# A change to a kernel

A Trainium2 kernel in raw Bass for eight cores. Each change is traced through the code before it is run; then its result is given, and at the end why.

## The inputs

From the reference program:

~~~python
kernel_name = 'mk_recurrent_d1_jaxref_1024_a2216e'
def setup_inputs(seed: int = 0):
    np.random.seed(seed)
    _w = jnp.asarray
    def _L0_attn_setup():
        import jax, jax.numpy as jnp
        import numpy as np
        import math
        from functools import partial
        N_HEAD = 16
        CHUNK = 64
        key = jax.random.key(seed)
        ks = jax.random.split(key, 5)
        B, T, D = (4, 4096, 1024)
        s = 0.02
        return {'x': jax.random.normal(ks[0], (B, T, D), jnp.float32), 'Wq': jax.random.normal(ks[1], (D, D), jnp.float32) * s, 'Wk': jax.random.normal(ks[2], (D, D), jnp.float32) * s, 'Wv': jax.random.normal(ks[3], (D, D), jnp.float32) * s, 'Wo': jax.random.normal(ks[4], (D, D), jnp.float32) * s, 'alpha_raw': jnp.zeros((1, N_HEAD, 1, 1), jnp.float32), 'beta_raw': jnp.zeros((1, N_HEAD, 1, 1), jnp.float32)}
    _L0_attn_in = _L0_attn_setup()
    def _L0_ffn_setup():
        import math
        import jax, jax.numpy as jnp
        import numpy as np
        B, T, D = (4, 4096, 1024)
        H = 16
        HD = D // H
        CAP = int(4096 * 0.125)
        DFF = int(D * 4 * 2 / 3)
        EPS = 1e-06
        def rmsnorm(x, g):
            return x * jax.lax.rsqrt(jnp.mean(x * x, axis=-1, keepdims=True) + EPS) * g
        key = jax.random.key(seed)
        ks = jax.random.split(key, 9)
        s = lambda k, shape: jax.random.normal(k, shape, jnp.float32) * 0.02
        return {'x': jax.random.normal(ks[0], (B, T, D), jnp.float32), 'w_router': s(ks[1], (D,)), 'W_qkv': s(ks[2], (3 * D, D)), 'W_out': s(ks[3], (D, D)), 'g1': jnp.ones((D,), jnp.float32), 'g2': jnp.ones((D,), jnp.float32), 'W1': s(ks[4], (DFF, D)), 'W2': s(ks[5], (DFF, D)), 'W3': s(ks[6], (D, DFF))}
    _L0_ffn_in = _L0_ffn_setup()
    _d = {
        "L0_attn_x": _L0_attn_in["x"],
        "L0_attn_Wq": _L0_attn_in["Wq"],
        "L0_attn_Wk": _L0_attn_in["Wk"],
        "L0_attn_Wv": _L0_attn_in["Wv"],
        "L0_attn_Wo": _L0_attn_in["Wo"],
        "L0_attn_alpha_raw": _L0_attn_in["alpha_raw"],
        "L0_attn_beta_raw": _L0_attn_in["beta_raw"],
        "L0_ffn_w_router": _L0_ffn_in["w_router"],
        "L0_ffn_W_qkv": _L0_ffn_in["W_qkv"],
        "L0_ffn_W_out": _L0_ffn_in["W_out"],
        "L0_ffn_g1": _L0_ffn_in["g1"],
        "L0_ffn_g2": _L0_ffn_in["g2"],
        "L0_ffn_W1": _L0_ffn_in["W1"],
        "L0_ffn_W2": _L0_ffn_in["W2"],
        "L0_ffn_W3": _L0_ffn_in["W3"],
    }
    _x0 = _d["L0_attn_x"]
    _d["L0_attn_x"] = jax.random.normal(jax.random.fold_in(jax.random.key(seed), 1), (16, 2048, 1024), dtype=_x0.dtype)
    del _x0
    return _d
~~~

## The kernel

This version passes the check below. Parts that the changes do not touch are left out, as marked.

~~~python
from contextlib import ExitStack
import numpy as np
import concourse.bass as bass
import concourse.mybir as mybir
from concourse.bass_utils import run_bass_kernel_spmd
from concourse.bass_core_rust import IndirectOffsetOnAxis
F32 = mybir.dt.float32
BF16 = mybir.dt.bfloat16
I32 = mybir.dt.int32
U8 = mybir.dt.uint8
AF = mybir.ActivationFunctionType
ALU = mybir.AluOpType
AX = mybir.AxisListType
NEG = -1e30
DTSZ = {F32: 4, BF16: 2, I32: 4}
class Arena:
    def __init__(self, ap, nbytes):
        self.ap = ap
        self.nbytes = nbytes
        self.off = 0
    def mark(self):
        return self.off
    def reset(self, mark=0):
        self.off = mark
    def al(self, shape, dtype):
        sz = DTSZ[dtype]
        free = 1
        for d in shape[1:]:
            free *= d
        nb = free * sz
        off = (self.off + 127) & ~127
        assert off + nb <= self.nbytes, f"arena overflow: need {nb} at {off}, cap {self.nbytes}"
        self.off = off + nb
        v = self.ap[:, off:off + nb].bitcast(dtype)
        if len(shape) == 3:
            v = v.rearrange("p (a b) -> p a b", a=shape[1])
        elif len(shape) == 4:
            v = v.rearrange("p (a b c) -> p a b c", a=shape[1], b=shape[2])
        if shape[0] < 128:
            v = v[0:shape[0]]
        return v
class Signals:
    def __init__(self, sem):
        self.sem = sem
        self.n = dict.fromkeys(sem, 0)
        self.at = {}
    def restart(self):
        self.n = dict.fromkeys(self.sem, 0)
    def up(self, name, inst, by=1):
        inst.then_inc(self.sem[name], by)
        self.n[name] += by
    def mark(self, label, name):
        self.at[label] = (self.sem[name], self.n[name])
    def of(self, *label):
        return self.at.get(label, (None, 0))
class Counting:
    def __getattr__(self, name):
        return self._call
    def _call(self, *args, **kw):
        return self
SEMS = {
# ... lines 62 to 70 left out
def build_program(cfg):
    T = cfg["T"]
    R = cfg["R"]
    D = 1024
    H = 16
    DH = 64
    C = 64
    NCH = T // C
    NT = T // 128
    CAP = T // 4
    NCAP = CAP // 128
    DFFP = cfg["DFFP"]
    KFF = DFFP // 128
    NF = 4 * (H // 2)
    SLABS = 5
    GROUPS = NCH // 4 + 1
    NP = H // 2
    LV = 6
    WIN = 8
    nc = bass.Bass("TRN2", target_bir_lowering=False, detect_race_conditions=True)
    def ext(name, shape, dt=F32):
        return nc.dram_tensor(name, shape, dt, kind="ExternalInput").ap()
    def internal(name, shape, dt=F32):
        return nc.dram_tensor(name, shape, dt, kind="Internal").ap()
# ... lines 95 to 112 left out
    y_out = nc.dram_tensor("y", [R, T, D], F32, kind="ExternalOutput").ap()
# ... lines 114 to 124 left out
    def sbf(n, s, d=F32):
        return ctx.enter_context(nc.sbuf_tensor(n, s, d))
    with ctx:
# ... lines 128 to 148 left out
        fine_sb = sbf("fine_sb", [128, NT])
        cnt_sb = sbf("cnt_sb", [128, 3, NT])
        rki32 = [sbf(f"rki32_{i}", [128, NT], I32) for i in range(R)]
        idx_sb = [sbf(f"idx_sb{i}", [128, NCAP], I32) for i in range(R)]
        prs_sb = sbf("prs_sb", [128, NCAP, 8])
        pbn_sb = sbf("pbn_sb", [128, NCAP, 2, 6])
        pmv_sb = sbf("pmv_sb", [128, NCAP, 2])
        fst_sb = sbf("fst_sb", [128, NCAP, 4])
        fmax_sb = [sbf(f"fmax_sb{i}", [128, 2]) for i in range(4)]
        fsum_sb = [sbf(f"fsum_sb{i}", [128, 2]) for i in range(4)]
        frec_sb = [sbf(f"frec_sb{i}", [128, 2]) for i in range(4)]
        ARENA_KB = 186
        AR = sbf("AR", [128, ARENA_KB * 1024], U8)
        ar = Arena(AR[:], ARENA_KB * 1024)
        wk_sb = ar.al([128, 8, D], BF16)
        wv_sb = ar.al([128, 8, D], BF16)
        wq_sb = ar.al([128, 8, D], BF16)
        wo_sb = ar.al([128, 8, D], BF16)
        base = ar.mark()
        xnT = [ar.al([128, 8, 512], BF16) for _ in range(3)]
        qT_sb = [ar.al([128, NP, 512], BF16) for _ in range(2)]
        ksq_sb = ar.al([128, NP, C], F32)
        kss_sb = ar.al([128, NP], F32)
        krn_sb = ar.al([128, NP], F32)
        kn_sb = [ar.al([128, NP, C], BF16) for _ in range(2)]
        ka_sb = [ar.al([128, NP, C], BF16) for _ in range(2)]
        kT_sb = [ar.al([128, NP, C], BF16) for _ in range(2)]
        NL_sb = [[ar.al([128, 2, NP, C], BF16) for _ in range(2)] for _ in range(2)]
        U_sb = [ar.al([128, NP, C], BF16) for _ in range(2)]
        v_sb = [ar.al([128, NP, C], BF16) for _ in range(2)]
        vb_sb = [ar.al([128, NP, C], BF16) for _ in range(2)]
        W_sb = ar.al([128, NP, C], BF16)
        Mt_sb = ar.al([128, NP, C], BF16)
        Mn_sb = ar.al([128, NP, C], BF16)
        sm_sb = ar.al([128, NP, C], F32)
        smax_sb = ar.al([128, NP], F32)
        ssum_sb = ar.al([128, NP], F32)
        srec_sb = ar.al([128, NP], F32)
        attn_sb = ar.al([128, NP, C], BF16)
        attnT_sb = ar.al([128, NP, C], BF16)
        coT_sb = [ar.al([128, NP, 128], BF16) for _ in range(2)]
        st_sb = [ar.al([128, D], BF16) for _ in range(2)]
        beside = ar.mark()
        x_t = [ar.al([128, D], F32) for _ in range(4)]
        xnb_t = [ar.al([128, D], BF16) for _ in range(2)]
        prod_t = [ar.al([128, D], BF16) for _ in range(2)]
        diag_t = [ar.al([128, 128], F32) for _ in range(4)]
        sbcast = ar.al([128, T], F32)
        cmp_t = [ar.al([128, T], BF16) for _ in range(2)]
        tie_t = [ar.al([128, 128], BF16) for _ in range(2)]
        ar.reset(beside)
        xe_t = [ar.al([128, D], F32) for _ in range(4)]
        g_t = [ar.al([128, D], F32) for _ in range(4)]
        se_t = [ar.al([128, D], BF16) for _ in range(4)]
        ar.reset(base)
        xsel_sb = ar.al([128, NCAP, D], F32)
        mk_z = ar.mark()
        z_sb = ar.al([128, NCAP, D], F32)
        mk_h = ar.mark()
        h_sb = ar.al([128, NCAP, D], BF16)
        hT_sb = ar.al([128, 8, CAP], BF16)
        mk_wA = ar.mark()
        wA_sb = ar.al([128, 8, D], BF16)
        mk_wB = ar.mark()
        wB_sb = ar.al([128, 8, D], BF16)
        mk_qk = ar.mark()
        qkT_sb = ar.al([128, 16, CAP], BF16)
        ET_sb = [ar.al([128, 2, NCAP, 128], BF16) for _ in range(3)]
        mk_oT = ar.mark()
        oT_sb = ar.al([128, 8, CAP], BF16)
        w12_sb = [ar.al([128, 8, 256], BF16) for _ in range(3)]
# ... lines 220 to 236 left out
        pbW = [ctx.enter_context(nc.psum_tensor(f"pbW{i}", [128, 1024], F32)) for i in range(4)]
        pb = [pbW[i // 2][:, (i % 2) * 512:(i % 2) * 512 + 512] for i in range(8)]
        sem = {n: ctx.enter_context(nc.semaphore("s_" + n)) for ns in SEMS.values() for n in ns}
        sig = Signals(sem)
        of = sig.of
        def barrier(e, who, *key):
            for n in SEMS[who]:
                sig.mark((*key, n), n)
            for n in sem:
                s, value = of(*key, n)
                if value > 0:
                    e.wait_ge(s, value)
        def rows(j):
            return slice(j * 128, (j + 1) * 128)
        def cols(t):
            return slice(t * 512, (t + 1) * 512)
        def half(i):
            return slice(64 * i, 64 * i + 64)
        def toks(n):
            return slice(n * C, n * C + C)
        def blk(bank):
            return bank.rearrange("p (h c) -> p h c", h=NP)
        def over(cols8):
            return cols8.unsqueeze(2).to_broadcast([128, NP, C])
        U_B, S_B = pb[0], pb[1]
        N_B, L_B, NL_B = pb[2], pb[3], pbW[1]
        KB, VB, GB, AB = pb[4], pb[5], pb[6], pb[7]
        def ahead_of(n):
            return (2 * (n - 8), 2 * (n - 8) + 1) if 8 <= n < 16 else ()
        def group(k):
            first = [(0, 2 * k), (0, 2 * k + 1)] if k < NCH // 4 else []
            return first + ([(1, 2 * k - 2), (1, 2 * k - 1)] if k else [])
        SPREAD = (10, 12, 14, 16)
        def selected_at(r, n):
            if r:
                return []
            return {25: [(0, 0)], 26: [(0, 1)], 27: [(0, 2)], 28: [(0, 3)], 31: [(1, 0), (1, 1)]}.get(n, [])
        def load(e, name, out, in_, *label):
            sig.up(name, e.dma_start(out=out, in_=in_), 16)
            sig.mark(label, name)
        def load_x(e, r, j):
            load(e, f"x{j % 4}", x_t[j % 4][:], x_in[r, rows(j), :], "x", r, j)
        def store_xnb(e, r, j):
            e.wait_ge(*of("xnb", r, j))
            load(e, f"xb{j % 2}", xnb_dram[r, rows(j), :], xnb_t[j % 2][:], "xnb stored", r, j)
        def load_window(e, r, w):
            for j in range(4 * w, 4 * w + 4):
                e.wait_ge(*of("xnb stored", r, j))
            if w >= 3:
                e.wait_ge(*of("vproj mm", r, WIN * (w - 2) - 1))
            for kt in range(8):
                sig.up(f"w{w}", e.dma_start(out=xnT[w % 3][:, kt, :], in_=xnb_dram[r, cols(w), rows(kt)],
                                            transpose=True), 16)
            sig.mark(("xnT", r, w), f"w{w}")
        def store_s(e, r, m):
            e.wait_ge(*of("s", r, m, 1))
            load(e, f"st{m % 2}", s_dram[r, rows(m), :], st_sb[m % 2][:], "s stored", r, m)
        def store_selected(e, r, qb):
            e.wait_ge(*of("p h", r, qb))
            load(e, f"xs{qb}", xsel_dram[r, rows(qb), :], x_t[qb][:], "xsel stored", r, qb)
            load(e, f"hs{qb % 2}", hb_dram[r, rows(qb), :], xnb_t[qb % 2][:], "h stored", r, qb)
        def load_index(e, r):
            e.wait_ge(*of("index", r))
            sig.up(f"ix{r}", e.dma_start(out=idx_sb[r][:], in_=idx_dram[r].rearrange("(n p) o -> p (n o)", p=128),
                                         allow_slow_non_contiguous=True), 16)
            sig.mark(("idx", r), f"ix{r}")
        def load_last(e, k):
            for t, (r, m) in enumerate(group(k)):
                if k:
                    store_y(e, k - 1, t) if t == 3 else None
                    if t < len(group(k - 1)):
                        e.wait_ge(*of("y", k - 1, t))
                e.wait_ge(*of("s stored", r, m))
                load(e, f"ex{t}", xe_t[t][:], x_in[r, rows(m), :], "ex", k, t)
                load(e, f"es{t}", se_t[t][:], s_dram[r, rows(m), :], "es", k, t)
        def store_y(e, k, t):
            if t < len(group(k)):
                r, m = group(k)[t]
                e.wait_ge(*of("out", k, t))
                load(e, f"ey{t}", y_out[r, rows(m), :], xe_t[t][:], "y", k, t)
        def ff_slab(e, r, o):
            if o >= SLABS:
                e.wait_ge(*of("w2 mm", r, o - SLABS))
            load(e, f"wf{o % SLABS}", w12_sb[o % SLABS][:], w12b_dram[o], "w12", r, o)
        def ff_begin(e, r):
# ... lines 322 to 326 left out
            for kt in range(8):
                sig.up("hT", e.dma_start(out=hT_sb[:, kt, :], in_=hb_dram[r, :, rows(kt)], transpose=True), 16)
            sig.mark(("f hT", r), "hT")
            if r:
                e.wait_ge(*of("w3 mm", r - 1, 0, NCAP - 1))
# ... lines 332 to 340 left out
        def store_gp(e, r, qb):
            e.wait_ge(*of("silu p", r, qb))
            load(e, "gp", gp_dram[r][rows(qb), :], z_sb[:, qb, :], "gp stored", r)
# ... lines 344 to 435 left out
        def po_done(inst, *label):
            sig.up("po", inst)
            sig.mark(label, "po")
        def scale_kv(e, r, n):
            e.wait_ge(*of("kn", r, n))
            if n >= 2:
                e.wait_ge(*of("W mm", r, n - 2))
            po_done(e.tensor_tensor(ka_sb[n % 2][:], kn_sb[n % 2][:], over(na_sb[:]), ALU.mult), "ka", r, n)
            e.wait_ge(*of("v", r, n))
            if n >= 2:
                e.wait_ge(*of("state mm", r, n - 2))
            po_done(e.tensor_tensor(vb_sb[n % 2][:], v_sb[n % 2][:], over(nb_sb[:]), ALU.mult), "vb", r, n)
        def scale_attn(e, r, n):
            e.wait_ge(*of("s rec", r, n))
            if n:
                e.wait_ge(*of("attnT mm", r, n - 1))
            po_done(e.tensor_tensor(attn_sb[:], sm_sb[:], over(srec_sb[:]), ALU.mult), "attn", r, n)
        def scale_E(e, r, j):
            w = 128 * (j % 4 + 1)
            e.wait_ge(*of("f rec", r, j))
            po_done(e.tensor_tensor(E_sb[j % 4][:, :, 0:w], E_sb[j % 4][:, :, 0:w],
                                    frec_sb[j % 4][:].unsqueeze(2).to_broadcast([128, 2, w]), ALU.mult), "E", r, j)
        def cast_weights(e, piece):
            if piece < 8:
                out, in_ = wqkvb_dram[rows(piece), :], wqkvT_d[rows(piece), :]
            elif piece == 8:
                out, in_ = woutb_dram, woutT_d
            elif piece < 9 + KFF:
                out, in_ = w12b_dram[piece - 9], w12_d[piece - 9]
            else:
                part = slice(256 * (piece - 9 - KFF), 256 * (piece - 8 - KFF))
                out, in_ = w3b_dram[part, :], w3T_d[part, :]
            sig.up("pc", e.dma_start(out=out, in_=in_), 16)
        def scatter_tokens(e, r, j, last):
            e.wait_ge(*of("ranks", r))
            sig.up("sc", e.indirect_dma_start(
                out=idx_dram[r], out_offset=IndirectOffsetOnAxis(rki32[r][:, j:j + 1], 0),
                in_=tok_sb[r][:, j:j + 1], in_offset=None, bounds_check=last, oob_is_err=False), 16)
            sig.mark(("index", r), "sc")
        def gather_rows(e, r, last):
            e.wait_ge(*of("idx", r))
            for qb in range(NCAP):
# ... lines 478 to 482 left out
                sig.up(f"xg{r}", e.indirect_dma_start(
                    out=x_t[qb][:], out_offset=None, in_=x_in.rearrange("r t d -> (r t) d"),
                    in_offset=IndirectOffsetOnAxis(idx_sb[r][:, qb:qb + 1], 0),
                    bounds_check=last, oob_is_err=False), 16)
            sig.mark(("xr", r), f"xg{r}")
        def gather_gate(e, k, t, last):
            r, m = group(k)[t]
            e.wait_ge(*of("g", k, t))
            sig.up(f"ga{t}", e.indirect_dma_start(
                out=g_t[t][:], out_offset=None, in_=gp_dram[r],
                in_offset=IndirectOffsetOnAxis(rki32[r][:, m:m + 1], 0), bounds_check=last, oob_is_err=False), 16)
            sig.mark(("ga", k, t), f"ga{t}")
        def gpsimd_program(e):
            last = e.alloc_register("last_selected")
# ... lines 497 to 499 left out
            for name, w, d in (("wk", wk_sb, wqkvT3_d[1]), ("wv", wv_sb, wqkvT3_d[2]),
                               ("wq", wq_sb, wqkvT3_d[0]), ("wo", wo_sb, woT_d)):
                sig.up(name, e.dma_start(out=w[:], in_=d.rearrange("(k p) o -> p k o", p=128)), 16)
                sig.mark((name,), name)
            pieces = 9 + KFF + DFFP // 256
            scale_kv(e, 0, 0)
# ... lines 506 to 538 left out
        def ac_done(inst, *label):
            sig.up("ac", inst)
            sig.mark(label, "ac")
        def ac_copy(e, label, out, in_, *waits):
            for w in waits:
                e.wait_ge(*of(*w))
            ac_done(e.activation(out, in_, AF.Copy), *label)
        def inverse_root(e, key, out, tmp, in_, *label):
            e.wait_ge(*of(key, *label))
            ac_done(e.activation(tmp, in_, AF.Ln), key, "ln", *label)
            e.wait_ge(*of(key, "ln", *label))
            ac_done(e.activation(out, tmp, AF.Exp, scale=-0.5), key, "root", *label)
        def ln_rstd(e, r, j):
            c = slice(j, j + 1)
            inverse_root(e, "var", rstd_sb[r][:, c], fine_sb[:, c], ve_sb[r][:, c], r, j)
        def ln_rows(e, r, j):
            c = slice(j, j + 1)
            e.wait_ge(*of("nmr", r, j))
            if j >= 2:
                e.wait_ge(*of("xnb stored", r, j - 2))
            elif r:
                e.wait_ge(*of("xnb stored", 0, NT - 2 + j))
            ac_done(e.activation(xnb_t[j % 2][:], x_t[j % 4][:], AF.Identity, bias=nmr_sb[r][:, c],
                                 scale=rstd_sb[r][:, c]), "xnb", r, j)
        def ac_chunks_begin(e, r):
            square_k(e, r, 0)
            invert_norm(e, r, 0)
            copy_v(e, r, 0)
            copy_kT(e, r, 0)
        def square_k(e, r, n):
            e.wait_ge(*of("kproj mm", r, n))
            if n:
                e.wait_ge(*of("k ss", r, n - 1))
            ac_done(e.activation(ksq_sb[:], blk(KB), AF.Square), "k square", r, n)
        def invert_norm(e, r, n):
            inverse_root(e, "k norm2", krn_sb[:], krn_sb[:], kss_sb[:], r, n)
        def copy_v(e, r, n):
            ac_copy(e, ("v", r, n), v_sb[n % 2][:], blk(VB), ("vproj mm", r, n))
        def copy_kT(e, r, n):
            ac_copy(e, ("kT", r, n), kT_sb[n % 2][:], blk(GB), ("kT mm", r, n))
        def copy_s(e, r, m, nn):
            if m >= 2:
                e.wait_ge(*of("s stored", r, m - 2))
            ac_copy(e, ("s", r, m, nn), st_sb[m % 2][:, cols(nn)], VB, ("wo mm", r, m, nn))
        def copy_NL(e, r, n, li):
            out = NL_sb[n % 2][(li + 1) % 2]
            if li < 4:
                ac_copy(e, ("NL", r, n, li), out[:].rearrange("p a h c -> p (a h c)"), NL_B[:, :], ("NL mm", r, n, li))
            else:
                ac_copy(e, ("NL", r, n, li), out[:, 1, :, :], blk(L_B), ("NL mm", r, n, li))
        def copy_co(e, r, n):
            ac_copy(e, ("co", r, n), coT_sb[(n // 2) % 2][:, :, half(n % 2)], blk(VB), ("out mm", r, n))
        def ac_chunk(e, r, n):
            ahead = n + 1 < NCH
            tiles = ahead_of(n) if r == 0 else ()
            before = ahead_of(n - 1) if r == 0 and n else ()
            if n >= 3:
                copy_s(e, r, (n - 3) // 2, (n - 1) % 2)
            copy_NL(e, r, n, 0)
            if n:
                ac_copy(e, ("W", r, n - 1), W_sb[:], blk(GB), ("W mm", r, n - 1))
                copy_co(e, r, n - 1)
            if before:
                ln_rstd(e, 1, before[1])
            copy_NL(e, r, n, 1)
            if ahead:
                square_k(e, r, n + 1)
            copy_NL(e, r, n, 2)
            if ahead:
                invert_norm(e, r, n + 1)
            if n:
                ac_copy(e, ("Mn", r, n), Mn_sb[:], blk(GB), ("Mn mm", r, n))
            if tiles:
                ln_rstd(e, 1, tiles[0])
            for b, qb in selected_at(r, n):
                inverse_root(e, "p var", prs_sb[:, qb, 2:3], prs_sb[:, qb, 1:2], prs_sb[:, qb, 0:1], b, qb)
            copy_NL(e, r, n, 3)
            if ahead:
                copy_kT(e, r, n + 1)
            e.wait_ge(*of("s sub", r, n))
            ac_done(e.activation(sm_sb[:], sm_sb[:], AF.Exp, scale=0.125), "exp", r, n)
            if ahead:
                copy_v(e, r, n + 1)
            copy_NL(e, r, n, 4)
            if tiles:
                ln_rows(e, 1, tiles[0])
            for b, qb in selected_at(r, n):
                inverse_root(e, "p mean", prs_sb[:, qb, 5:6], prs_sb[:, qb, 4:5], prs_sb[:, qb, 3:4], b, qb)
            if r == 0 and n in SPREAD:
                q = SPREAD.index(n)
                if q == 0:
                    e.wait_ge(*of("counts", 0, NT - 1))
                ac_copy(e, ("sbcast", 1, q), sbcast[:, cols(q)], AB, ("spread", 1, q))
            if before:
                ln_rows(e, 1, before[1])
            if n:
                e.wait_ge(*of("out mm", r, n - 1))
            ac_copy(e, ("attnT", r, n), attnT_sb[:], blk(AB), ("attnT mm", r, n))
        def ac_chunks_end(e, r):
            copy_s(e, r, NT - 2, 1)
            copy_co(e, r, NCH - 1)
            for nn in range(2):
                copy_s(e, r, NT - 1, nn)
        def last_gate(e, k):
            for t, (r, m) in enumerate(group(k)):
                e.wait_ge(*of("ex", k, t))
                if k and t < len(group(k - 1)):
                    e.wait_ge(*of("out", k - 1, t))
                ac_done(e.activation(g_t[t][:], xe_t[t][:], AF.Silu, bias=nmr_sb[r][:, m:m + 1],
                                     scale=rstd_sb[r][:, m:m + 1]), "g", k, t)
        def ac_feed_forward(e, r):
            def copy_qk(hp, a):
                e.wait_ge(*of("f qk mm", r, hp, a))
                ac_done(e.activation(qkT_sb[:, 8 * a + hp, :], pb[0], AF.Copy, scale=1.0 if a else 0.125),
                        "f qk", r, hp, a)
            for a in range(2):
                copy_qk(0, a)
            for j in range(NF + 3):
                if j < NF:
# ... lines 658 to 663 left out
                    for i in range(2):
                        ac_done(e.activation(E_sb[j % 4][:, i, 0:w], pbW[1 + j % 2][:, 512 * i:512 * i + w], AF.Exp,
                                             bias=fmax_sb[j % 4][:, i:i + 1], accum_out=fsum_sb[j % 4][:, i:i + 1]),
                                "f exp", r, j)
                    if j % 4 < 2 and j // 4 + 1 < NP:
                        copy_qk(j // 4 + 1, j % 4)
                if j >= 3 and (j - 3) % 4 == 3:
                    hp = (j - 3) // 4
                    ac_copy(e, ("oT", r, hp), oT_sb[:, hp, :], pb[1], ("oT mm", r, hp))
            for qb in range(NCAP):
                e.wait_ge(*of("z", r, qb, 1))
                ac_done(e.activation(h_sb[:, qb, :], z_sb[:, qb, :], AF.Square, accum_out=fst_sb[:, qb, 0:1]),
                        "f sq", r, qb)
                inverse_root(e, "f mean", fst_sb[:, qb, 3:4], fst_sb[:, qb, 2:3], fst_sb[:, qb, 1:2], r, qb)
                ac_copy(e, ("f2 hT", r, qb), hT_sb[:, :, rows(qb)], tr_bank(qb), ("f2 mm", r, qb))
            for o in range(KFF):
                e.wait_ge(*of("w1 mm", r, o))
                if o >= 2:
                    e.wait_ge(*of("gT", r, o - 2))
                ac_done(e.activation(su_sb[o % 2][:], pb[2 * (o % 2)], AF.Silu), "silu", r, o)
            for qb in range(NCAP):
                e.wait_ge(*of("xp", r, 1, qb))
# ... lines 686 to 713 left out
        def dv_done(inst, *label):
            sig.up("dv", inst)
            sig.mark(label, "dv")
        def statistics(e, bn, mv, ve, x, key, *label):
            for h in range(2):
                dv_done(e.bn_stats(bn[:, h, :], x[:, cols(h)]), key, "bn", *label)
            e.wait_ge(*of(key, "bn", *label))
            dv_done(e.bn_aggr(mv, bn.rearrange("p a b -> p (a b)")), key, "mv", *label)
            e.wait_ge(*of(key, "mv", *label))
            dv_done(e.tensor_scalar(ve, mv[:, 1:2], 1e-5, None, ALU.add), key, *label)
        def ln_stats(e, r, j):
            e.wait_ge(*of("x", r, j))
            statistics(e, bn_sb[:, j % 2, :, :], mv_sb[r][:, j, :], ve_sb[r][:, j:j + 1], x_t[j % 4], "var", r, j)
        def ln_score(e, r, j):
            if j >= 2:
                e.wait_ge(*of("score", r, j - 2))
            elif r:
                e.wait_ge(*of("score", 0, NT - 1))
            dv_done(e.scalar_tensor_tensor(prod_t[j % 2][:], x_t[j % 4][:], mv_sb[r][:, j, 0:1], wrb_sb[:],
                                           ALU.subtract, ALU.mult, accum_out=sc_sb[r][:, j:j + 1]), "score", r, j)
        def ln_shift(e, r, j):
            e.wait_ge(*of("var", "root", r, j))
            dv_done(e.tensor_scalar(nmr_sb[r][:, j:j + 1], mv_sb[r][:, j, 0:1], rstd_sb[r][:, j:j + 1], -1.0,
                                    ALU.mult, ALU.mult), "nmr", r, j)
        def score_quarter(e, r, q):
# ... lines 739 to 744 left out
            e.wait_ge(*of("fine 1", r, q))
            dv_done(e.tensor_scalar(f, f, -0.5, 1.5, ALU.mult, ALU.add), "fine 2", r, q)
            e.wait_ge(*of("fine 2", r, q))
            dv_done(e.tensor_tensor(f, f, rstd_sb[r][:, c], ALU.mult), "fine 3", r, q)
# ... lines 749 to 758 left out
        def count_before(e, r, j):
# ... lines 760 to 765 left out
            if j:
                dv_done(e.tensor_scalar(cmp_t[j % 2][:, 0:128 * j], sbcast[:, 0:128 * j], mine, 0.0, ALU.is_ge, ALU.add,
                                        accum_out=cnt_sb[:, 0, j:j + 1]), "counts before", r, j)
            else:
                dv_done(e.memset(cnt_sb[:, 0, 0:1], 0.0), "counts before", r, j)
            dv_done(e.scalar_tensor_tensor(tie_t[j % 2][:], sbcast[:, rows(j)], mine, lowtri_sb[:], ALU.is_equal,
                                           ALU.mult, accum_out=cnt_sb[:, 2, j:j + 1]), "counts tie", r, j)
        def count_after(e, r, j):
            dv_done(e.tensor_scalar(cmp_t[j % 2][:, 128 * j:T], sbcast[:, 128 * j:T], sc_sb[r][:, j:j + 1], 0.0,
                                    ALU.is_gt, ALU.add, accum_out=cnt_sb[:, 1, j:j + 1]), "counts", r, j)
        def ranks(e, r):
            e.wait_ge(*of("counts", r, NT - 1))
            dv_done(e.tensor_tensor(fine2_sb[:], cnt_sb[:, 0, :], cnt_sb[:, 1, :], ALU.add), "rank 0", r)
            e.wait_ge(*of("rank 0", r))
            dv_done(e.tensor_tensor(fine2_sb[:], fine2_sb[:], cnt_sb[:, 2, :], ALU.add), "rank 1", r)
            e.wait_ge(*of("rank 1", r))
            dv_done(e.tensor_copy(rki32[r][:], fine2_sb[:]), "ranks", r)
        def select_stats(e, r, qb):
            e.wait_ge(*of("xr", r))
            statistics(e, pbn_sb[:, qb, :, :], pmv_sb[:, qb, :], prs_sb[:, qb, 0:1], x_t[qb], "p var", r, qb)
        def select_mean(e, r, qb):
            e.wait_ge(*of("p var", "root", r, qb))
            dv_done(e.tensor_scalar(prs_sb[:, qb, 6:7], pmv_sb[:, qb, 1:2], prs_sb[:, qb, 2:3], prs_sb[:, qb, 2:3],
                                    ALU.mult, ALU.mult), "p square", r, qb)
            e.wait_ge(*of("p square", r, qb))
            dv_done(e.tensor_scalar(prs_sb[:, qb, 3:4], prs_sb[:, qb, 6:7], 1e-6, None, ALU.add), "p mean", r, qb)
        def select_rows(e, r, qb):
            dv_done(e.tensor_scalar(x_t[qb][:], x_t[qb][:], pmv_sb[:, qb, 0:1], prs_sb[:, qb, 2:3],
                                    ALU.subtract, ALU.mult), "p xsel", r, qb)
            e.wait_ge(*of("p mean", "root", r, qb))
            e.wait_ge(*of("p xsel", r, qb))
            if qb >= 2:
                e.wait_ge(*of("h stored", r, qb - 2))
            elif r:
                e.wait_ge(*of("h stored", 0, qb + 2))
            else:
                e.wait_ge(*of("xnb stored", 1, NT - 2 + qb))
            dv_done(e.scalar_tensor_tensor(xnb_t[qb % 2][:], x_t[qb][:], prs_sb[:, qb, 5:6], g12_sb[:, 0, :],
                                           ALU.mult, ALU.mult), "p h", r, qb)
        def sum_k(e, r, n):
            e.wait_ge(*of("k square", r, n))
            dv_done(e.tensor_reduce(kss_sb[:], ksq_sb[:], axis=AX.X, op=ALU.add), "k ss", r, n)
            e.wait_ge(*of("k ss", r, n))
            dv_done(e.tensor_scalar(kss_sb[:], kss_sb[:], 1e-24, 65536.0, ALU.max, ALU.mult), "k norm2", r, n)
        def norm_k(e, r, n):
            e.wait_ge(*of("k norm2", "root", r, n))
            dv_done(e.scalar_tensor_tensor(kn_sb[n % 2][:], blk(KB), 256.0, over(krn_sb[:]), ALU.mult, ALU.mult),
                    "kn", r, n)
        def mask_G(e, r, n):
            e.wait_ge(*of("G mm", r, n))
            dv_done(e.tensor_tensor(NL_sb[n % 2][0][:].rearrange("p a h c -> p a (h c)"),
                                    GB.unsqueeze(1).to_broadcast([128, 2, 512]),
                                    mNL_sb[:].rearrange("p a h c -> p a (h c)"), ALU.mult), "NL", r, n, -1)
        def copy_q(e, r, w, hp):
            e.wait_ge(*of("q mm", r, w, hp))
            dv_done(e.tensor_copy(qT_sb[w % 2][:, hp, :], KB), "q", r, w, hp)
        def add_U(e, r, n, li):
            before = U_sb[n % 2] if li else kn_sb[n % 2]
            e.wait_ge(*of("U mm", r, n, li))
            dv_done(e.tensor_tensor(U_sb[n % 2][:], blk(U_B), before[:], ALU.add), "U", r, n, li)
        def dv_chunks_begin(e, r):
            sum_k(e, r, 0)
            norm_k(e, r, 0)
            for hp in range(NP):
                copy_q(e, r, 0, hp)
            mask_G(e, r, 0)
        def beside_early(e, n):
            if n and ahead_of(n - 1):
                ln_shift(e, 1, ahead_of(n - 1)[1])
            if n in SPREAD:
                score_quarter(e, 1, SPREAD.index(n))
            if n < 8:
                count_before(e, 0, 2 * n)
                count_after(e, 0, 2 * n)
            if ahead_of(n):
                ln_stats(e, 1, ahead_of(n)[0])
                ln_score(e, 1, ahead_of(n)[0])
            if 17 <= n < 25:
                count_before(e, 1, 2 * (n - 17))
                count_after(e, 1, 2 * (n - 17))
            for b, qb in selected_at(0, n):
                select_stats(e, b, qb)
        def beside_middle(e, n):
            if ahead_of(n):
                ln_shift(e, 1, ahead_of(n)[0])
            for b, qb in selected_at(0, n):
                select_mean(e, b, qb)
# ... lines 853 to 868 left out
        def gate_s(e, k, t):
            e.wait_ge(*of("ga", k, t))
            e.wait_ge(*of("es", k, t))
            dv_done(e.tensor_tensor(g_t[t][:], se_t[t][:], g_t[t][:], ALU.mult), "sg", k, t)
        def add_x(e, k, t):
            e.wait_ge(*of("sg", k, t))
            dv_done(e.tensor_tensor(xe_t[t][:], xe_t[t][:], g_t[t][:], ALU.add), "out", k, t)
        def last_at(n, place):
            k, t = n // 4 - 1, {(0, "late"): 0, (1, "early"): 1, (1, "late"): 2, (2, "early"): 3}.get((n % 4, place), 4)
            return [(k, t)] if k >= 0 and t < len(group(k)) else []
        def dv_chunk(e, r, n):
            ahead = n + 1 < NCH
            add_U(e, r, n, 0)
            if r == 0:
                beside_early(e, n)
            for k, t in last_at(n, "early") if r else ():
                gate_s(e, k, t)
                add_x(e, k, t)
            add_U(e, r, n, 1)
            if n:
                e.wait_ge(*of("state mm", r, n - 1))
                dv_done(e.tensor_copy(Mt_sb[:], blk(S_B)), "Mt", r, n)
            if ahead:
                sum_k(e, r, n + 1)
            add_U(e, r, n, 2)
            e.wait_ge(*of("S mm", r, n))
            dv_done(e.tensor_reduce(smax_sb[:], blk(AB), axis=AX.X, op=ALU.max), "s max", r, n)
            if ahead:
                norm_k(e, r, n + 1)
            e.wait_ge(*of("s max", r, n))
            if n:
                e.wait_ge(*of("attn", r, n - 1))
            dv_done(e.tensor_tensor(sm_sb[:], blk(AB), over(smax_sb[:]), ALU.subtract), "s sub", r, n)
            add_U(e, r, n, 3)
            if r == 0:
                beside_middle(e, n)
            add_U(e, r, n, 4)
            e.wait_ge(*of("exp", r, n))
            dv_done(e.tensor_reduce(ssum_sb[:], sm_sb[:], axis=AX.X, op=ALU.add), "s sum", r, n)
            e.wait_ge(*of("s sum", r, n))
            dv_done(e.reciprocal(srec_sb[:], ssum_sb[:]), "s rec", r, n)
# ... lines 910 to 914 left out
            if r == 0:
                beside_late(e, n)
            for k, t in last_at(n, "late") if r else ():
                gate_s(e, k, t)
                add_x(e, k, t)
        def dv_feed_forward(e, r):
            if r:
                e.wait_ge(*of("gp stored", r - 1))
            for qb in range(NCAP):
                for nn in range(2):
                    e.wait_ge(*of("f v mm", r, qb, nn))
                    dv_done(e.tensor_copy(vn_sb[:, qb, cols(nn)], pb[2 + (2 * qb + nn) % 4]), "f v", r, qb, nn)
            for j in range(NF + 3):
                if j < NF:
# ... lines 929 to 932 left out
                    dv_done(e.tensor_reduce(fmax_sb[j % 4][:],
                                            pbW[1 + j % 2][:].rearrange("p (i c) -> p i c", i=2)[:, :, 0:w],
                                            axis=AX.X, op=ALU.max, negate=True), "f max", r, j)
                if 1 <= j <= NF:
                    e.wait_ge(*of("f exp", r, j - 1))
# ... lines 938 to 948 left out
            for qb in range(NCAP):
                for nn in range(2):
                    e.wait_ge(*of("wout mm", r, qb, nn))
                    dv_done(e.tensor_tensor(z_sb[:, qb, cols(nn)], pb[2 + nn], xsel_sb[:, qb, cols(nn)], ALU.add),
                            "z", r, qb, nn)
                e.wait_ge(*of("f sq", r, qb))
                dv_done(e.tensor_scalar(fst_sb[:, qb, 1:2], fst_sb[:, qb, 0:1], 1.0 / D, 1e-6, ALU.mult, ALU.add),
                        "f mean", r, qb)
                e.wait_ge(*of("f mean", "root", r, qb))
                dv_done(e.scalar_tensor_tensor(h_sb[:, qb, :], z_sb[:, qb, :], fst_sb[:, qb, 3:4], g12_sb[:, 1, :],
                                               ALU.mult, ALU.mult), "f2 h", r, qb)
            for o in range(KFF):
                e.wait_ge(*of("w2 mm", r, o))
                e.wait_ge(*of("silu", r, o))
                dv_done(e.tensor_tensor(gT_sb[:, o, :], pb[2 * (o % 2) + 1], su_sb[o % 2][:], ALU.mult), "gT", r, o)
            for nn in range(2):
                for qb in range(NCAP):
                    e.wait_ge(*of("w3 mm", r, nn, qb))
                    dv_done(e.tensor_tensor(z_sb[:, qb, cols(nn)], pb[4 + qb], z_sb[:, qb, cols(nn)], ALU.add),
                            "xp", r, nn, qb)
        def vector_program(e):
# ... lines 970 to 981 left out
            for q in range(T // 512):
                score_quarter(e, 0, q)
            dv_chunks_begin(e, 0)
            for n in range(NCH):
                dv_chunk(e, 0, n)
            for qb in (2, 3):
                select_stats(e, 1, qb)
                select_mean(e, 1, qb)
                select_rows(e, 1, qb)
            barrier(e, "vector", "feed forward")
            dv_feed_forward(e, 0)
            dv_feed_forward(e, 1)
            barrier(e, "vector", "second")
            dv_chunks_begin(e, 1)
            for n in range(NCH):
                dv_chunk(e, 1, n)
            for k in (GROUPS - 2, GROUPS - 1):
                for t in range(len(group(k))):
                    gate_s(e, k, t)
                    add_x(e, k, t)
            barrier(e, "vector", "end")
        def pe_done(inst, *label):
            sig.up("pe", inst)
            sig.mark(label, "pe")
        def products(e, out, lhsT, rhs, first):
            for hp in range(NP):
                for i in range(2):
                    inst = e.matmul(out[half(i), hp, :], lhsT[half(i), hp, :], rhs[half(i), hp, :],
                                    start=first and hp == 0, stop=True, skip_group_check=True,
                                    tile_position=(64 * i, 64 * i))
            return inst
        def transposes(e, out, in_):
            for hp in range(NP):
                for i in range(2):
                    inst = e.matmul(out[half(i), hp, :], in_[half(i), hp, :], id_bf[half(i), half(i)],
                                    start=hp == 0, stop=True, skip_group_check=True,
                                    tile_position=(64 * i, 64 * i))
            return inst
        def by_token(e, bank, n, w, part):
            for kt in range(4 * part, 4 * part + 4):
                for i in range(2):
                    inst = e.matmul(bank[half(i), :], xnT[(n // WIN) % 3][:, kt, toks(n % WIN)], w[:, kt, cols(i)],
                                    start=kt == 0, stop=kt == 7, skip_group_check=True,
                                    tile_position=(0, 64 * i))
            return inst
        def kproj(e, r, n, part):
            if part == 0:
                e.wait_ge(*of("wk"))
                e.wait_ge(*of("xnT", r, n // WIN))
                if n >= 2 and (n - 2) // WIN + 1 < NCH // WIN:
                    e.wait_ge(*of("q", r, (n - 2) // WIN + 1, (n - 2) % WIN))
            inst = by_token(e, KB, n, wk_sb, part)
            if part:
                pe_done(inst, "kproj mm", r, n)
        def vproj(e, r, n, part):
            if part == 0:
                e.wait_ge(*of("wv"))
                if n >= 2:
                    e.wait_ge(*of("co", r, n - 2))
            inst = by_token(e, VB, n, wv_sb, part)
            if part:
                pe_done(inst, "vproj mm", r, n)
        def qproj(e, r, w, hp):
            e.wait_ge(*of("wq"))
            e.wait_ge(*of("xnT", r, w))
            e.wait_ge(*of("kn", r, max(0, (w - 1) * WIN + hp + 1)))
            if w == 0 and hp:
                e.wait_ge(*of("q", r, w, hp - 1))
            for kt in range(8):
                inst = e.matmul(KB, wq_sb[:, kt, rows(hp)], xnT[w % 3][:, kt, :], start=kt == 0, stop=kt == 7)
            pe_done(inst, "q mm", r, w, hp)
        def k_transposed(e, r, n):
            e.wait_ge(*of("kn", r, n))
            if n >= 2:
                e.wait_ge(*of("Mn", r, n - 1))
            pe_done(transposes(e, blk(GB), kn_sb[n % 2]), "kT mm", r, n)
        def gram(e, r, n):
            e.wait_ge(*of("kT", r, n))
            pe_done(products(e, blk(GB), kT_sb[n % 2], kT_sb[n % 2], True), "G mm", r, n)
        def level(e, r, n, li):
            N, L = [NL_sb[n % 2][li % 2][:, i, :, :] for i in range(2)]
            e.wait_ge(*of("NL", r, n, li - 1))
            if li < 4:
                products(e, blk(N_B), L, N, True)
            if li < 5:
                pe_done(products(e, blk(L_B), N, L, True), "NL mm", r, n, li)
            if li:
                e.wait_ge(*of("U", r, n, li - 1))
            elif n:
                e.wait_ge(*of("U", r, n - 1, LV - 1))
            pe_done(products(e, blk(U_B), L, U_sb[n % 2] if li else kn_sb[n % 2], True), "U mm", r, n, li)
        def state(e, r, n):
            e.wait_ge(*of("vb", r, n))
            inst = products(e, blk(S_B), U_sb[n % 2], vb_sb[n % 2], n == 0)
            if n:
                e.wait_ge(*of("W", r, n))
                e.wait_ge(*of("Mt", r, n))
                inst = products(e, blk(S_B), W_sb, Mt_sb, False)
            pe_done(inst, "state mm", r, n)
        def state_transposed(e, r, n):
            e.wait_ge(*of("Mt", r, n))
            e.wait_ge(*of("W", r, n - 1))
            pe_done(transposes(e, blk(GB), Mt_sb), "Mn mm", r, n)
        def scores(e, r, n):
            if n:
                e.wait_ge(*of("attnT", r, n - 1))
            e.wait_ge(*of("q", r, n // WIN, NP - 1))
            e.matmul(AB, id_bf[:], smask_sb[:], start=True, stop=False, skip_group_check=True)
            q = qT_sb[(n // WIN) % 2][:, :, toks(n % WIN)]
            pe_done(products(e, blk(AB), q, kT_sb[n % 2], False), "S mm", r, n)
        def attn_transposed(e, r, n):
            e.wait_ge(*of("attn", r, n))
            if r == 0 and n in SPREAD:
                e.wait_ge(*of("sbcast", 1, SPREAD.index(n)))
            pe_done(transposes(e, blk(AB), attn_sb), "attnT mm", r, n)
        def forget(e, r, n):
            e.wait_ge(*of("U", r, n, LV - 1))
            e.wait_ge(*of("ka", r, n))
            pe_done(products(e, blk(GB), ka_sb[n % 2], U_sb[n % 2], True), "W mm", r, n)
        def outputs(e, r, n):
            if n >= 2:
                e.wait_ge(*of("s", r, (n - 2) // 2, n % 2))
            if n:
                e.wait_ge(*of("Mn", r, n))
                products(e, blk(VB), Mn_sb, qT_sb[(n // WIN) % 2][:, :, toks(n % WIN)], True)
            e.wait_ge(*of("attnT", r, n))
            pe_done(products(e, blk(VB), v_sb[n % 2], attnT_sb, n == 0), "out mm", r, n)
        def project_out(e, r, m, nn):
            n = 2 * m + 2 + nn
            e.wait_ge(*of("wo"))
            e.wait_ge(*of("co", r, min(n, NCH) - 1))
            if n + 1 < NCH:
                e.wait_ge(*of("v", r, n + 1))
            elif n > NCH:
                e.wait_ge(*of("s", r, m, 0))
            for kt in range(8):
                inst = e.matmul(VB, coT_sb[m % 2][:, kt, :], wo_sb[:, kt, cols(nn)], start=kt == 0, stop=kt == 7)
            pe_done(inst, "wo mm", r, m, nn)
        def spread(e, r, q, bank):
            e.wait_ge(*of("diag", r, q))
            for i in range(4):
                inst = e.matmul(bank[:, rows(i)], ones_sb[:], diag_t[i][:], start=True, stop=True, skip_group_check=True)
            pe_done(inst, "spread", r, q)
        def pe_chunks_begin(e, r):
            for part in range(2):
                kproj(e, r, 0, part)
            for part in range(2):
                vproj(e, r, 0, part)
            for hp in range(NP):
                qproj(e, r, 0, hp)
            k_transposed(e, r, 0)
            gram(e, r, 0)
        def pe_chunk(e, r, n):
# ... lines 1135 to 1144 left out
            if n:
                state(e, r, n - 1)
            level(e, r, n, 2)
            scores(e, r, n)
# ... lines 1149 to 1156 left out
            level(e, r, n, 4)
            if r == 0 and n in SPREAD:
                spread(e, 1, SPREAD.index(n), AB)
            if ahead:
# ... lines 1161 to 1167 left out
        def pe_chunks_end(e, r):
            outputs(e, r, NCH - 1)
            for nn in range(2):
                project_out(e, r, NT - 1, nn)
        def tr_bank(qb):
            return pb[6 + qb % 2].bitcast(BF16).rearrange("p (k c) -> p k c", k=8)
        def tr4_bank(j):
            return pb[6 + j % 2].bitcast(BF16).rearrange("p (i k c) -> p i k c", i=2, k=4)
# ... lines 1176 to 1189 left out
        def f_qk(e, r, hp, a):
            w = wA_sb if hp // 4 else wB_sb
            e.wait_ge(*of("f wqk", r, hp // 4))
            if a:
                e.wait_ge(*of("f qk", r, hp, 0))
            elif hp:
                e.wait_ge(*of("f qk", r, hp - 1, 1))
            for kt in range(8):
                inst = e.matmul(pb[0], w[:, kt, 512 * a + 128 * (hp % 4):512 * a + 128 * (hp % 4 + 1)], hT_sb[:, kt, :],
                                start=kt == 0, stop=kt == 7)
            pe_done(inst, "f qk mm", r, hp, a)
# ... lines 1201 to 1216 left out
        def f_turn(e, r, j):
            e.wait_ge(*of("E", r, j))
            if j >= 2:
                e.wait_ge(*of("ET", r, j - 2))
            elif r:
                e.wait_ge(*of("xp", r - 1, 1, NCAP - 1))
            for i in range(2):
                for kb in range(j % 4 + 1):
                    inst = e.transpose(tr4_bank(j)[:, i, kb, :], E_sb[j % 4][:, i, rows(kb)], id_bf[:])
            pe_done(inst, "ET mm", r, j)
# ... lines 1227 to 1239 left out
        def f_turn_h(e, r, qb):
            e.wait_ge(*of("f2 h", r, qb))
            if qb >= 2:
                e.wait_ge(*of("f2 hT", r, qb - 2))
            for kt in range(8):
                inst = e.transpose(tr_bank(qb)[:, kt, :], h_sb[:, qb, rows(kt)], id_bf[:])
            pe_done(inst, "f2 mm", r, qb)
# ... lines 1247 to 1326 left out
def make_consts(T, CAP):
    import ml_dtypes
    C = 64
# ... lines 1330 to 1336 left out
    tri = np.ascontiguousarray(np.tile(tri, (2, 1, 1)))
    smask = np.where(t_i[None, :] > t_i[:, None], NEG, 0.0).astype(ml_dtypes.bfloat16)
    smask = np.ascontiguousarray(np.tile(smask, (2, 8)))
# ... lines 1340 to 1343 left out
def make_inputs_map(cfg, xshard, Wq, Wk, Wv, Wo, alpha_raw, beta_raw, w_router,
                    W_qkv, W_out, g1, g2, W1, W2, W3):
    T, R, DFFP = cfg["T"], cfg["R"], cfg["DFFP"]
    CAP = T // 4
    D = 1024
    tr = lambda w: np.ascontiguousarray(np.asarray(w, np.float32).T)
    DFF = W1.shape[0]
# ... lines 1351 to 1368 left out
_CFG = dict(T=2048, R=2, DFFP=2816)
_N_CORES = 8
_BUILT = None
def _get_program():
    global _BUILT
    if _BUILT is None:
        _BUILT = build_program(_CFG)
    return _BUILT
# ... lines 1377 to 1393 left out
~~~

## The check

Each version is built for the chip and then run in the instruction-level simulator with its race detector on. The run must end, and the outputs must be finite and agree with the reference within bounds. A version can fail by a data race, a semaphore race, a deadlock, NaN or inf, wrong values, a read of memory that it has not written, or a refusal by the build. The simulator fills memory that was never written with NaN and refuses most reads of bytes that still belong to an earlier tile. The race detector takes semaphore waits and drains, with what follows from them, as order. Queue order serves between TensorE's matmuls and transposes, except in the row-tile case below; on another engine it does not order a compute instruction's write after an earlier compute instruction's read, whatever the distance. It also counts as data races, when nothing orders them, two engines on one PSUM bank and 32-partition quadrant, reads included; two matmuls from different row tiles of one tiling mode into one bank and quadrant; and two Pool instructions in which different Q7 cores both read or both write the same 16 partitions, the cores being counted from each operand's start partition. A wait on an engine's compute instruction covers its earlier compute instructions. Most reads of SBUF or PSUM bytes last written under another tensor's name are refused, padding included.

## Change 1, to the kernel above

~~~diff
--- before.py
+++ after.py
@@ -170,11 +170,10 @@
         ksq_sb = ar.al([128, NP, C], F32)
         kss_sb = ar.al([128, NP], F32)
         krn_sb = ar.al([128, NP], F32)
-        kn_sb = [ar.al([128, NP, C], BF16) for _ in range(2)]
         ka_sb = [ar.al([128, NP, C], BF16) for _ in range(2)]
         kT_sb = [ar.al([128, NP, C], BF16) for _ in range(2)]
-        NL_sb = [[ar.al([128, 2, NP, C], BF16) for _ in range(2)] for _ in range(2)]
-        U_sb = [ar.al([128, NP, C], BF16) for _ in range(2)]
+        NUL_sb = [[ar.al([128, 3, NP, C], BF16) for _ in range(2)] for _ in range(2)]
+        kn_sb = U_sb = [NUL_sb[i][0][:, 1, :, :] for i in range(2)]
         v_sb = [ar.al([128, NP, C], BF16) for _ in range(2)]
         vb_sb = [ar.al([128, NP, C], BF16) for _ in range(2)]
         W_sb = ar.al([128, NP, C], BF16)
@@ -258,8 +257,8 @@
             return bank.rearrange("p (h c) -> p h c", h=NP)
         def over(cols8):
             return cols8.unsqueeze(2).to_broadcast([128, NP, C])
-        U_B, S_B = pb[0], pb[1]
-        N_B, L_B, NL_B = pb[2], pb[3], pbW[1]
+        NU_B = pbW[0][:].rearrange("p (h a c) -> p h a c", h=NP, a=2)
+        L_B, S_B = pb[2], pb[3]
         KB, VB, GB, AB = pb[4], pb[5], pb[6], pb[7]
         def ahead_of(n):
             return (2 * (n - 8), 2 * (n - 8) + 1) if 8 <= n < 16 else ()
@@ -581,11 +580,11 @@
                 e.wait_ge(*of("s stored", r, m - 2))
             ac_copy(e, ("s", r, m, nn), st_sb[m % 2][:, cols(nn)], VB, ("wo mm", r, m, nn))
         def copy_NL(e, r, n, li):
-            out = NL_sb[n % 2][(li + 1) % 2]
+            out = NUL_sb[n % 2][(li + 1) % 2]
+            ac_copy(e, ("L", r, n, li), out[:, 2, :, :], blk(L_B), ("L mm", r, n, li))
             if li < 4:
-                ac_copy(e, ("NL", r, n, li), out[:].rearrange("p a h c -> p (a h c)"), NL_B[:, :], ("NL mm", r, n, li))
-            else:
-                ac_copy(e, ("NL", r, n, li), out[:, 1, :, :], blk(L_B), ("NL mm", r, n, li))
+                ac_copy(e, ("N", r, n, li), out[:, 0, :, :], NU_B[:, :, 0, :], ("U mm", r, n, li))
+            sig.mark(("NL", r, n, li), "ac")
         def copy_co(e, r, n):
             ac_copy(e, ("co", r, n), coT_sb[(n // 2) % 2][:, :, half(n % 2)], blk(VB), ("out mm", r, n))
         def ac_chunk(e, r, n):
@@ -809,20 +808,24 @@
             dv_done(e.tensor_scalar(kss_sb[:], kss_sb[:], 1e-24, 65536.0, ALU.max, ALU.mult), "k norm2", r, n)
         def norm_k(e, r, n):
             e.wait_ge(*of("k norm2", "root", r, n))
+            if n >= 2:
+                e.wait_ge(*of("state mm", r, n - 2))
             dv_done(e.scalar_tensor_tensor(kn_sb[n % 2][:], blk(KB), 256.0, over(krn_sb[:]), ALU.mult, ALU.mult),
                     "kn", r, n)
         def mask_G(e, r, n):
             e.wait_ge(*of("G mm", r, n))
-            dv_done(e.tensor_tensor(NL_sb[n % 2][0][:].rearrange("p a h c -> p a (h c)"),
+            dv_done(e.tensor_tensor(NUL_sb[n % 2][0][:, 0:3:2, :, :].rearrange("p a h c -> p a (h c)"),
                                     GB.unsqueeze(1).to_broadcast([128, 2, 512]),
                                     mNL_sb[:].rearrange("p a h c -> p a (h c)"), ALU.mult), "NL", r, n, -1)
         def copy_q(e, r, w, hp):
             e.wait_ge(*of("q mm", r, w, hp))
             dv_done(e.tensor_copy(qT_sb[w % 2][:, hp, :], KB), "q", r, w, hp)
         def add_U(e, r, n, li):
-            before = U_sb[n % 2] if li else kn_sb[n % 2]
+            before, after = [NUL_sb[n % 2][(li + k) % 2][:, 1, :, :] for k in range(2)]
             e.wait_ge(*of("U mm", r, n, li))
-            dv_done(e.tensor_tensor(U_sb[n % 2][:], blk(U_B), before[:], ALU.add), "U", r, n, li)
+            if li == 1:
+                e.wait_ge(*of("ka", r, n))
+            dv_done(e.tensor_tensor(after, NU_B[:, :, 1, :], before, ALU.add), "U", r, n, li)
         def dv_chunks_begin(e, r):
             sum_k(e, r, 0)
             norm_k(e, r, 0)
@@ -1003,11 +1006,11 @@
         def pe_done(inst, *label):
             sig.up("pe", inst)
             sig.mark(label, "pe")
-        def products(e, out, lhsT, rhs, first):
+        def products(e, out, lhsT, rhs, first, starts=(0,)):
             for hp in range(NP):
                 for i in range(2):
-                    inst = e.matmul(out[half(i), hp, :], lhsT[half(i), hp, :], rhs[half(i), hp, :],
-                                    start=first and hp == 0, stop=True, skip_group_check=True,
+                    inst = e.matmul(out[half(i), hp], lhsT[half(i), hp, :], rhs[half(i), hp],
+                                    start=first and hp in starts, stop=True, skip_group_check=True,
                                     tile_position=(64 * i, 64 * i))
             return inst
         def transposes(e, out, in_):
@@ -1059,17 +1062,20 @@
             e.wait_ge(*of("kT", r, n))
             pe_done(products(e, blk(GB), kT_sb[n % 2], kT_sb[n % 2], True), "G mm", r, n)
         def level(e, r, n, li):
-            N, L = [NL_sb[n % 2][li % 2][:, i, :, :] for i in range(2)]
+            tile = NUL_sb[n % 2][li % 2]
+            N, U, L = [tile[:, a, :, :] for a in range(3)]
             e.wait_ge(*of("NL", r, n, li - 1))
-            if li < 4:
-                products(e, blk(N_B), L, N, True)
             if li < 5:
-                pe_done(products(e, blk(L_B), N, L, True), "NL mm", r, n, li)
+                pe_done(products(e, blk(L_B), N, L, True), "L mm", r, n, li)
             if li:
                 e.wait_ge(*of("U", r, n, li - 1))
             elif n:
                 e.wait_ge(*of("U", r, n - 1, LV - 1))
-            pe_done(products(e, blk(U_B), L, U_sb[n % 2] if li else kn_sb[n % 2], True), "U mm", r, n, li)
+            if li < 4:
+                inst = products(e, NU_B, L, tile[:, 0:2, :, :].rearrange("p a h c -> p h a c"), True, (0, 4))
+            else:
+                inst = products(e, NU_B[:, :, 1, :], L, U, True, (0, 4))
+            pe_done(inst, "U mm", r, n, li)
         def state(e, r, n):
             e.wait_ge(*of("vb", r, n))
             inst = products(e, blk(S_B), U_sb[n % 2], vb_sb[n % 2], n == 0)
~~~

### Trace

1. The diff, hunk by hunk.
 - Arena: separate `kn_sb`, `NL_sb` and `U_sb` become four tiles `NUL_sb[i][j]` of `[128, 3, NP, C]` (N, U, L). `kn_sb` and `U_sb` both name the U part of `NUL_sb[i][0]`.
 - PSUM names: `NU_B` is `pbW[0]` (banks 0 and 1) as (h a c); `L_B` is `pb[2]`; `S_B` is `pb[3]`.
 - `copy_NL`: ScalarE copies L from `L_B` after "L mm", then, for li < 4, N from `NU_B[:, :, 0, :]` after "U mm".
 - `norm_k`: a new wait on "state mm" n-2.
 - `mask_G`: writes parts 0 and 2 of tile 0.
 - `add_U`: reads `NU_B[:, :, 1, :]`, ping-pongs between the U parts, and waits on "ka" at li 1.
 - `products`: new `starts`; indices become `[half(i), hp]`.
 - `level`: one matmul per head now makes N and U together; L goes first.

2. Space. Old bytes per partition: kn 2×1024, NL 4×2048, U 2×1024, in all 12288. New: 4×3072 = 12288. The arena does not grow, and each size is a multiple of 128, so no padding is added.

3. Is the new matmul operand legal? `NU_B[half(i), hp]` is `[64, 2, 64]` with steps 64 and 1, so 128 contiguous fp32 columns. Heads 0 to 3 fill columns 0 to 511 (bank 0), heads 4 to 7 fill bank 1, and no output crosses a bank. The rhs `tile[:, 0:2, :, :].rearrange("p a h c -> p h a c")` sliced the same way is `[64, 2, 64]` with steps 512 and 1. The lhsT is `[64, 64]`. Shapes agree.

4. Do the start flags reset both banks? With `starts` (0, 4), head 0 clears bank 0 and head 4 clears bank 1, for each i on its own two quadrants. Heads 1 to 3 and 5 to 7 find clear bits and overwrite. At li 4 and 5 only the a=1 columns are written, with the same starts. The Trainium skill's PSUM page describes exactly this: `first_mm` clears the bits of the bank over the quadrants written, and a write on a clear bit overwrites. Closed.

5. Does the ping-pong end where `U_sb` looks? `add_U` at li writes tile (li+1)%2: li 0 gives tile 1, li 1 tile 0, li 5 tile 0. `U_sb[n % 2]` is the U part of tile 0, so `forget` and `state` read the last value. Level li reads tile li%2, whose U part is kn at li 0 and `add_U` li-1's result afterwards. Closed.

6. Is kn still needed when `add_U` li 1 overwrites it? Readers are the transposes and level 0 (earlier on TensorE than "U mm" li 1, which is waited for), `add_U` li 0 (level 1 waits for "U" li 0 before its "U mm"), and Pool's `scale_kv`, closed by `if li == 1: e.wait_ge(*of("ka", r, n))`. Can that wait hang? "ka" n needs "kn" n and "W mm" n-2, both from earlier work. Most of the Pool loop is in left-out lines of `gpsimd_program`, so its order there cannot be checked further.

7. Does `norm_k` for n+1 overwrite U that is still read? In chunk 1 it writes slot 0 and waits for "state mm" 1-1 = 0. In chunk n it waits for "state mm" n-1, for which the "Mt" copy a few lines earlier already waits, so no new cycle arises. For n-1 ≥ 1, `state` waits for "W" n-1, hence `forget` n-1 is also done. For n-1 = 0 the place of `forget` is in left-out lines of `pe_chunk`.

8. Are SBUF writes of N and L safe? `copy_NL` li writes tile (li+1)%2, last read by level li-1. "L mm" li follows that on TensorE, so its wait covers those reads. `mask_G` follows "G mm" of the next use of the slot. The mark `sig.mark(("NL", r, n, li), "ac")` stands after both copies, so level li+1 waits for both. Closed.

9. Can TensorE overwrite `NU_B` while it is read? "U mm" li+1 is preceded by waits on "NL" li (ScalarE's N copy) and "U" li (VectorE's add). Across chunks, level 0 of n+1 waits for "U" n at LV-1, and N of li 3 was covered by "NL" 3. Closed.

10. What orders the two readers of `NU_B` against each other? ScalarE: `ac_copy(e, ("N", r, n, li), out[:, 0, :, :], NU_B[:, :, 0, :], ("U mm", r, n, li))`. VectorE: `e.wait_ge(*of("U mm", r, n, li))`, then `dv_done(e.tensor_tensor(after, NU_B[:, :, 1, :], before, ALU.add), ...)`.
 Take r 0, n 0, li 0. Both wait for the same TensorE increment. ScalarE reads columns h·128 + 0..63 and VectorE h·128 + 64..127. For heads 0 to 3 that is bank 0, for 4 to 7 bank 1, on all four quadrants. The bytes are disjoint; bank and quadrants are the same.

11. Does any other wait order them? ScalarE's copy is preceded by the L copy, which waits for "L mm" only; neither waits for "U" li. `add_U` li 0 waits for nothing of "N", "L" or "NL" at li 0. At li 1 it also waits for "ka", a Pool signal of kn. At li 1 to 3, "U mm" li follows "NL" li-1 and "U" li-1, which orders older accesses only. So the pair is open at li 0, 1, 2 and 3 of every chunk.

12. Do plain reads count? The PSUM page of the Trainium skill states that a ScalarE read with a VectorE read on one bank and quadrant collides even at disjoint columns, and the check counts reads too. Before the change N lay in `pb[2]` and U in `pb[0]`, so these two readers used different banks; the packing into `pbW[0]` brought them together.

13. Weighing. Addresses, start flags, slot lifetimes and the new waits close as far as the printed lines show. The unordered N copy and `add_U` on banks 0 and 1 are certain on every schedule, first at r 0, n 0, li 0, before any output exists. The forecast is a PSUM bank conflict reported as a data race.

Verdict before the run: it fails with a data race (chance of passing: 4 in 100).

### Result

The version failed with a data race.

~~~text
PsumBankConflict: PSUM bank conflict (core 0): DVE READ(pbW0) and the earlier Activation READ(pbW0) both use PSUM bank 0, partitions 0-31, and nothing orders them: the earlier instruction is Activation instruction #60 and engine DVE is only synchronized with Activation instructions through #58.
Prior Instruction I-5128 : ACT Activation out=[dt.bfloat16@AR_set+57984:[[95232, 128], [1, 512]]] in=[dt.float32@pbW0_set:[[1024, 128], [128, 8], [1, 64]], 0, 1, 0] func=ActivationFunctionType.Copy  update:S[s_ac]++1
Current Instruction I-1126 : DVE TensorTensor out=[dt.bfloat16@AR_set+58496:[[95232, 128], [1, 512]]] in=[dt.float32@pbW0_set+64:[[1024, 128], [128, 8], [1, 64]], dt.bfloat16@AR_set+56960:[[95232, 128], [1, 512]]] op=AluOpType.add  update:S[s_dv]++1
~~~

## Trying a fix

Steps 10 and 11 found it: the Activation READ(pbW0), columns 0 to 63 of each head, is the N copy; the DVE READ at `pbW0_set+64` is `add_U`. DVE is synchronized only through #58, not #60. The N copy must wait for "U" of its level.

~~~diff
--- before.py
+++ after.py
@@ -584,5 +584,5 @@
             ac_copy(e, ("L", r, n, li), out[:, 2, :, :], blk(L_B), ("L mm", r, n, li))
             if li < 4:
-                ac_copy(e, ("N", r, n, li), out[:, 0, :, :], NU_B[:, :, 0, :], ("U mm", r, n, li))
+                ac_copy(e, ("N", r, n, li), out[:, 0, :, :], NU_B[:, :, 0, :], ("U mm", r, n, li), ("U", r, n, li))
             sig.mark(("NL", r, n, li), "ac")
         def copy_co(e, r, n):
~~~

At levels 0 to 3 the N copy now follows `add_U`, and "NL" with "U" still guards the next TensorE write. The risk is a cycle: VectorE's printed waits before each `add_U` are met by ScalarE work placed before that N copy, `square_k` before level 2 and `invert_norm` before level 3. Left-out lines of `pe_chunk`, `beside_late` and the Pool loop could still hide a deadlock or a race on the shared kn and U tile; that risk is moderate. Chance of passing: 80 in 100.

The patched version passed the check.

The run confirms, in the simulator only (the patched version was not run on a chip), that the conflict is gone and that the added wait closes no cycle. The patch cures the fault and keeps the packed matmul. It gives up any overlap of the N copy with `add_U` of its level, also where they would use different banks, and ScalarE's later work queues behind that wait. With the wait for "U", the one for "U mm" is redundant.

## Why change 1 failed

The deciding rule is the check's, and the Trainium skill's PSUM page agrees: ScalarE and VectorE reads of one bank and quadrant at the same time raise `PSUM_COLLISION` and mostly return wrong data. A chip would be harmed wherever the two reads are in one bank and quadrant at the same time (not run).

The trace in hindsight. The forecast was right. Steps 10 to 12 decided it and hold: one increment releases both readers, no wait orders them, and reads count. Recounted: 12288 bytes before and after; four heads of 128 fp32 columns fill one bank.

The pass of the patched version settles, for the simulator only, the doubts left by steps 6 and 7 on left-out lines of `gpsimd_program` and `pe_chunk`: the "ka" wait does not hang, and the reuse of the U slots is accepted. The trace named no second fault, and none showed.

To carry over. When a change packs two PSUM results into one bank, list every engine that evacuates them: a ScalarE read and a VectorE read of one bank and quadrant need an order between them, by a wait or a chain of waits, even on disjoint columns.
